# A change to a kernel

A Trainium2 kernel in raw Bass. Each change is traced through the code before it is run; then its result is given, and at the end why.

## The inputs

The reference program's inputs, by name, type and shape:

~~~text
x: float32 [16, 256, 256]
ctx_512: float32 [16, 256, 128]
L0_attn_Wq: float32 [256, 256]
L0_attn_Wk: float32 [256, 256]
L0_attn_Wv: float32 [256, 256]
L0_attn_lambda_params: float32 [4]
L0_attn_g1: float32 [256]
L0_attn_g2: float32 [16]
L0_attn_g3: float32 [256]
L0_attn_W1: float32 [256, 256]
L0_attn_W2: float32 [256, 256]
L0_xattn_Wq: float32 [256, 256]
L0_xattn_bq: float32 [256]
L0_xattn_Wk: float32 [128, 256]
L0_xattn_bk: float32 [256]
L0_xattn_Wv: float32 [128, 256]
L0_xattn_bv: float32 [256]
L0_ffn_wi: float32 [1024, 256]
L0_ffn_bi: float32 [1024]
L0_ffn_wo: float32 [256, 1024]
L0_ffn_bo: float32 [256]
L0_ffn_lora_A: float32 [8, 16, 256]
L0_ffn_lora_B: float32 [8, 1024, 16]
L0_ffn_gate_w: float32 [8, 256]
L0_ffn_gate_b: float32 [8]
~~~

## The kernel

This version passes the check below. Parts that the changes do not touch are left out, as marked.

~~~python
from contextlib import ExitStack
import numpy as np
import concourse.bass as bass
from concourse import mybir
F32 = mybir.dt.float32
F32R = mybir.dt.float32r
BF16 = mybir.dt.bfloat16
ALU = mybir.AluOpType
ACT = mybir.ActivationFunctionType
AX_X = mybir.AxisListType.X
P = 128
UNITS = 16
T = 256
TT = T // P
D = 256
KD = D // P
H, HD = 16, 16
GT = P // H
GROUPS = T // GT
# ... lines 20 to 27 left out
SLOT_FULL = 16 * (UNITS // 2)
class Unit:
    def __init__(self, pair, offset, least):
        self.pair, self.offset = pair, offset
        self.index = 2 * pair + offset
        self.slot = offset % 2
        self.turn = pair + offset // 2
        self.least = least
    def has(self, back):
        return self.least >= back
    def before(self, back):
        return Unit(self.pair, self.offset - back, self.least - back)
def nth(u, per_unit, k, loops=0):
    return u.index * per_unit + (k + loops * UNITS * per_unit)
def landed(u, dmas=1, loops=0):
    return u.turn * (16 * dmas) + 16 * dmas + loops * SLOT_FULL * dmas
def over_units(eng, units, stages):
    last = max(lag for lag, _ in stages)
    deepest = 4 if last <= 2 else 6
    assert last + 2 <= deepest and units % 2 == 0
    def step(t, pair=None):
        for lag, emit in stages:
            if pair is not None:
                emit(Unit(pair, t - lag, deepest - lag))
            elif 0 <= t - lag < units:
                emit(Unit(0, t - lag, t - lag))
    for t in range(deepest):
        step(t)
    with eng.Fori(deepest // 2, units // 2) as pair:
        for t in range(2):
            step(t, pair)
    for t in range(units, units + last):
        step(t)
def decoder(nc, x, ctx_512, Wq, Wk, Wv, lam, g1, g2, g3, W1, W2,
            xWq, xbq, xWk, xbk, xWv, xbv, wi, bi, wo, bo, lora_A, lora_B, gate_w, gate_b, out):
    assert x.shape == (UNITS, T, D)
    with ExitStack() as ctx:
        names = set()
        def sb(name, shape, dt=F32, where=ctx):
            return where.enter_context(nc.sbuf_tensor(name, shape, dt))
        def sem(name):
            assert name not in names
            names.add(name)
            return ctx.enter_context(nc.semaphore(name))
        bank = [ctx.enter_context(nc.psum_tensor(f"bank{i}", [P, 512], F32)) for i in range(8)]
# ... lines 73 to 82 left out
        lbT = pair("lbT", [P, FF])
        gwT = pair("gwT", [P, KD, P])
        identf = sb("identf", [P, P])
        identb = sb("identb", [P, P], BF16)
        g1c = sb("g1c", [P, KD])
# ... lines 88 to 94 stand in the diff
        bqbk = sb("bqbk", [P, 1])
        bqk = sb("bqk", [P, 1])
        qfac = sb("qfac", [P, 1])
        slotmask = sb("slotmask", [P, GT])
        tril = sb("tril", [P, EX, EX])
        mhalf = sb("mhalf", [P, GROUPS])
        qkv_d = nc.dram_tensor("qkv_scratch", (3, UNITS, T, D), F32).ap()
        w_d = nc.dram_tensor("attn_scratch", (UNITS, T, D), F32).ap()
        x1_d = nc.dram_tensor("x1_scratch", (UNITS, T, D), F32).ap()
        x2_d = nc.dram_tensor("x2_scratch", (UNITS, T, D), F32).ap()
# ... lines 105 to 107 left out
        with ExitStack() as a:
            n_in = sb("n_in", [P, 2, D], F32, a)
            nat = {"q": n_in}
            for key in ("k", "v", "w1", "w2", "xq"):
                nat[key] = sb("n_" + key, [P, 2, D], F32, a)
# ... lines 113 to 124 left out
            g2raw = sb("g2raw", [P, H, HD], F32, a)
# ... lines 126 to 131 left out
        s_w = {k: sem("w_" + k) for k in ("early", "late", "small")}
# ... lines 133 to 151 left out
        with ExitStack() as a:
            xin = sb("xin", [P, 2, TT, D], F32, a)
            a_st = sb("a_st", [P, 2, TT, 6], F32, a)
            a_mv = sb("a_mv", [P, 2, TT, 2], F32, a)
            a_ve = sb("a_ve", [P, 2, TT], F32, a)
            a_rs = sb("a_rs", [P, 2, TT], F32, a)
            a_xn = sb("a_xn", [P, 2, TT, D], F32, a)
            a_xT = [pair(f"a_xT{i}", [P, KD, T], a) for i in range(2)]
            a_neg = sb("a_neg", [P, 2, 512], F32, a)
            a_exp = sb("a_exp", [P, 2, 512], F32, a)
            a_elu = sb("a_elu", [P, 2, 512], F32, a)
            a_out = sb("a_out", [P, 2, TT, 3 * D], F32, a)
        a_qk, a_v, a_negd, a_expd = sem("a_qk"), sem("a_v"), sem("a_negd"), sem("a_expd")
        a_elud, a_fin, a_vcopy = sem("a_elud"), sem("a_fin"), sem("a_vcopy")
        with ExitStack() as a:
            h_k = sb("h_k", [P, 2, 512], F32, a)
            h_v = sb("h_v", [P, 2, 512], F32, a)
            h_q = sb("h_q", [P, 2, 512], F32, a)
# ... lines 170 to 185 stand in the diff
            m_x = sb("m_x", [P, 2, TT, D], F32, a)
            m_sq = sb("m_sq", [P, TT, D], F32, a)
            m_ss = sb("m_ss", [P, TT * H], F32, a)
            m_ms = sb("m_ms", [P, TT * H], F32, a)
            m_rh = sb("m_rh", [P, TT * H], F32, a)
# ... lines 191 to 235 left out
        c_cturned, c_chi, c_clo = sem("c_cturned"), sem("c_chi"), sem("c_clo")
        c_cnhi, c_cnlo = sem("c_cnhi"), sem("c_cnlo")
        c_u, c_uhi, c_ulo = sem("c_u"), sem("c_uhi"), sem("c_ulo")
        c_s, c_mxd, c_mrd, c_nbd, c_pd, c_invd = sem("c_s"), sem("c_mxd"), sem("c_mrd"), sem("c_nbd"), sem("c_pd"), sem("c_invd")
        c_pturned, c_phi, c_plo = sem("c_pturned"), sem("c_phi"), sem("c_plo")
# ... lines 241 to 246 stand in the diff
            f_ve = sb("f_ve", [P, 2, TT], F32, a)
            f_rs = sb("f_rs", [P, 2, TT], F32, a)
            f_xn = sb("f_xn", [P, 2, TT, D], F32, a)
            f_xT = [pair(f"f_xT{i}", [P, KD, T], a) for i in range(2)]
            f_lT = sb("f_lT", [P, T], F32, a)
# ... lines 252 to 271 left out
            f_h1 = sb("f_h1", [P, 2, 512], F32, a)
            f_h2 = sb("f_h2", [P, 2, 512], F32, a)
            f_hs = sb("f_hs", [P, 2, 512], F32, a)
            f_hT = [pair(f"f_hT{i}", [P, FT, T], a) for i in range(2)]
            f_y = sb("f_y", [P, 2, TT, D], F32, a)
# ... lines 277 to 283 stand in the diff
        def blocks(key, rows, k):
            return [nat[key][:, m, k * P:(k + 1) * P] for m in rows]
        jobs = []
        for k in range(KD):
            jobs.append((blocks("q", (0, 1), k) + blocks("k", (0, 1), k), wqkvT, (k, 0, 512), k))
        for k in range(KD):
            jobs.append((blocks("v", (0, 1), k), wqkvT, (k, 512, 768), k))
        for key, dst in (("w1", w1T), ("w2", w2T)):
            jobs.append((blocks(key, (0, 1), 0) + blocks(key, (0, 1), 1), dst, None, None))
# ... lines 293 to 296 left out
        for j in range(0, FT, 2):
            jobs.append((blocks("wo", (0, 1), j) + blocks("wo", (0, 1), j + 1), woT, ("rows", j), None))
# ... lines 299 to 303 left out
        def target(part, at):
            if at is None:
                return part[:, :, :].rearrange("p a b -> p (a b)")
            if at[0] == "rows":
                return part[:, at[1]:at[1] + 2, :].rearrange("p a b -> p (a b)")
# ... lines 309 to 321 stand in the diff
            loads = [(nat["q"][:, m, :], Wq.rearrange("(h e) f -> e h f", e=HD)[8 * m:8 * m + 8]) for m in range(2)]
            loads += [(nat[k], w.rearrange("(m p) f -> p m f", p=P)) for k, w in
                      (("k", Wk), ("v", Wv), ("w1", W1), ("w2", W2), ("xq", xWq), ("xk", xWk), ("xv", xWv))]
            for dst, src in loads:
                sp.dma_start(dst if len(dst.shape) < 3 else dst[:, :, :], src).then_inc(s_w["early"], 16)
            small = [(g1c[:, :], g1.rearrange("(k p) -> p k", p=P)),
# ... lines 328 to 334 stand in the diff
                     (bqc[:, :], xbq.rearrange("(k p) -> p k", p=P)),
                     (bkc[:, :], xbk.rearrange("(k p) -> p k", p=P))]
            for dst, src in small:
                sp.dma_start(dst, src, allow_slow_non_contiguous=True).then_inc(s_w["small"], 16)
            sp.wait_ge(s_gclear, 1)
# ... lines 340 to 344 left out
            for dst, src in late:
                sp.dma_start(dst, src).then_inc(s_w["late"], 16)
            assert (len(loads), len(small), len(late)) == (N_EARLY, N_SMALL, N_LATE)
            sp.wait_ge(s_foldlo, 3)
            sp.wait_ge(s_wlo, len(jobs))
            def load_x(u):
                if u.has(2):
                    sp.wait_ge(ln_norm, nth(u, 1, -1, 0))
                apart(sp)
                sp.dma_start(xin[:, u.slot], x_t[u.index]).then_inc(ln_in[u.slot], 16)
            def store_qkv(u):
                sp.wait_ge(a_fin, nth(u, 2 * 3, 6))
                sp.wait_ge(a_vcopy, nth(u, 1, 1))
                for s in range(3):
                    sp.dma_start(tiles(qkv_d[s])[u.index],
                                 a_out[:, u.slot, :, s * D:(s + 1) * D]).then_inc(a_stored[u.slot], 16)
            over_units(sp, UNITS, [(0, load_x), (2, store_qkv)])
            for i in range(2):
                sp.wait_ge(a_stored[i], 3 * SLOT_FULL)
            def regroup(u, s):
                return qkv_d[s, u.index].rearrange("(g t) (h e) -> t h g e", t=GT, e=HD)
            def load_kv(u):
                if u.has(2):
                    sp.wait_ge(h_part["k"][3], nth(u, 1, -1))
                    sp.wait_ge(h_part["v"][3], nth(u, 1, -1))
                apart(sp)
                for dst, s, landing in ((h_k, 1, h_kin), (h_v, 2, h_vin)):
                    sp.dma_start(dst[:, u.slot].rearrange("p (g e) -> p g e", e=HD), regroup(u, s)).then_inc(landing[u.slot], 16)
            def load_q(u):
                if u.has(2):
                    sp.wait_ge(h_part["q"][3], nth(u, 1, -1))
                apart(sp)
                sp.dma_start(h_q[:, u.slot].rearrange("p (g e) -> p g e", e=HD), regroup(u, 0)).then_inc(h_qin[u.slot], 16)
            def store_w(u):
                sp.wait_ge(h_wd, nth(u, 1, 1))
# ... lines 380 to 386 stand in the diff
                if u.has(2):
                    sp.wait_ge(m_n1d, nth(u, 1, -1))
                    sp.wait_ge(m_xad, nth(u, 1, -1))
                apart(sp)
                sp.dma_start(m_w[:, u.slot], tiles(w_d)[u.index]).then_inc(m_in[u.slot], 16)
                sp.dma_start(m_x[:, u.slot], x_t[u.index]).then_inc(m_in[u.slot], 16)
            def store_x1(u):
                sp.wait_ge(m_yd, nth(u, 1, 1))
                apart(sp)
                sp.dma_start(x1_t[u.index], m_y[:, u.slot]).then_inc(stored[u.slot], 16)
            over_units(sp, UNITS, [(0, load_w), (2, store_x1)])
            for i in range(2):
                sp.wait_ge(stored[i], 2 * SLOT_FULL)
            def load_xc(u):
                if u.has(2):
                    sp.wait_ge(c_xbd, nth(u, 1, -1))
                    apart(sp)
                    sp.wait_ge(ln_norm, nth(u, 1, -1, 1))
                    apart(sp)
                    sp.wait_ge(c_cnlo, nth(u, 1, -1))
                    apart(sp)
                    sp.wait_ge(c_cturned, nth(u, 1, -1))
                apart(sp)
                sp.dma_start(c_x[:, u.slot], x1_t[u.index]).then_inc(ln_in[u.slot], 16)
                sp.dma_start(c_c[:, u.slot], ctx_t[u.index]).then_inc(c_cin[u.slot], 16)
            def store_x2(u):
                sp.wait_ge(c_yd, nth(u, 2, 2))
                apart(sp)
                sp.dma_start(x2_t[u.index], c_y[:, u.slot]).then_inc(stored[u.slot], 16)
# ... lines 416 to 421 stand in the diff
                    apart(sp)
                    sp.wait_ge(f_xbd, nth(u, 1, -1))
                apart(sp)
                sp.dma_start(f_x[:, u.slot], x2_t[u.index]).then_inc(ln_in[u.slot], 16)
            def store_out(u):
                sp.wait_ge(f_yd, nth(u, 2, 2))
                apart(sp)
                sp.dma_start(out_t[u.index], f_y[:, u.slot]).then_inc(stored[u.slot], 16)
            over_units(sp, UNITS, [(0, load_x2), (4, store_out)])
            for i in range(2):
                sp.wait_ge(stored[i], 4 * SLOT_FULL)
        def product(pe, acc, left, right, first=True, last=True, skip=False):
            for n, (a, b) in enumerate(((1, 0), (0, 1), (0, 0))):
# ... lines 435 to 438 left out
        def _(pe):
            pe.wait_ge(s_const, 1)
            pe.wait_ge(s_w["early"], 16 * N_EARLY)
            for n, (blks, _, _, _) in enumerate(jobs):
                if n == EARLY:
                    pe.wait_ge(s_w["late"], 16 * N_LATE)
                if n >= 4:
                    pe.wait_ge(s_stage, n - 3)
                for i, b in enumerate(blks):
# ... lines 448 to 471 left out
            def turn(dst, tile):
                for k in range(KD):
                    for i in range(TT):
                        ins = pe.transpose(dst[:, k * T + i * P:k * T + (i + 1) * P],
# ... lines 476 to 501 left out
            over_units(pe, UNITS, [(2, project), (1, turn_x)])
            pe.wait_ge(a_elud, 2 * UNITS)
            pe.wait_ge(a_vcopy, UNITS)
            PAIRS = [(2, 0), (0, 2), (1, 1), (1, 0), (0, 1), (0, 0)]
            def grouped(acc, wide, parts):
# ... lines 507 to 529 stand in the diff
                if u.has(2):
                    pe.wait_ge(m_lo, nth(u, 1, -1))
                turn(bank[u.slot], m_a2[:, u.slot]).then_inc(m_turned, 1)
            def hidden(u):
                pe.wait_ge(m_lo, nth(u, 1, 1))
# ... lines 535 to 552 left out
            over_units(pe, UNITS, [(2, hidden), (1, turn_attn), (2, mixed)])
            pe.wait_ge(m_yd, UNITS)
            def turn_cx(u):
                pe.wait_ge(c_cin[u.slot], landed(u))
# ... lines 557 to 605 left out
            over_units(pe, UNITS, [(2, scores), (1, turn_cx), (2, turn_p), (2, value), (1, queries), (2, crossed)])
            pe.wait_ge(c_yd, 2 * UNITS)
# ... lines 608 to 612 left out
            def adapters_in(u):
# ... lines 614 to 617 left out
                for n, w in enumerate((gwT, laT)):
# ... lines 619 to 682 left out
            over_units(pe, UNITS, [(2, adapters_in), (3, hidden_a), (2, turn_logits), (4, fed(0)),
                                   (3, hidden_b), (2, turn_masks), (1, turn_f), (4, fed(1))])
        @block.scalar
        def _(act):
            act.wait_ge(s_w["small"], 16 * N_SMALL)
            for n, (blks, _, _, k) in enumerate(jobs):
# ... lines 689 to 692 left out
                act.activation(stage[:, n % 2, 0:width], bank[n % 4][:, 0:width], ACT.Copy,
                               scale=g1c[:, k:k + 1] if k is not None else 1.0).then_inc(s_stage, 1)
            act.wait_ge(s_fold, 1)
            act.activation(flat(xqT[:, :, :]), bank[4][:, :], ACT.Copy).then_inc(s_foldc, 1)
            act.activation(flat(xkT[:, :, :]), bank[5][:, 0:2 * C], ACT.Copy).then_inc(s_foldc, 1)
            act.wait_ge(s_lam, 1)
            act.activation(lexp[:, :], lprod[:, :], ACT.Exp).then_inc(s_lamexp, 1)
            act.wait_ge(s_foldm, 1)
            act.activation(flat(mT[0][:, :, :]), bank[6][:, 0:2 * C], ACT.Copy).then_inc(s_folde, 1)
            act.activation(wbkrow[:, :], bank[7][:, 0:D], ACT.Copy).then_inc(s_folde, 1)
            act.activation(bqbk[:, :], bank[7][:, D:D + 1], ACT.Copy).then_inc(s_folde, 1)
            act.activation(bqk[:, :], bank[7][:, D + 8:D + 9], ACT.Copy).then_inc(s_folde, 1)
            act.activation(xwv[0][:, :], nat["xv"][:, 0, :], ACT.Copy).then_inc(s_folde, 1)
            act.wait_ge(s_foldlo, 3)
            act.wait_ge(s_wlo, len(jobs))
            def a_split(u):
                act.wait_ge(ln_turned, nth(u, 1, 1, 0))
                if u.has(2):
                    act.wait_ge(a_v, nth(u, 1, -1))
                act.activation(flat(a_xT[u.slot][0][:, :, :]), bank[4 * u.slot][:, :], ACT.Copy).then_inc(ln_hi, 1)
            def a_exps(u):
                for i in range(TT):
                    b = bank[4 * u.slot + 1 + i]
                    act.wait_ge(a_qk, nth(u, 2, i + 1))
                    act.activation(a_neg[:, i], b[:, :], ACT.Relu, scale=-1.0).then_inc(a_negd, 1)
                    act.wait_ge(a_negd, nth(u, 2, i + 1))
                    if u.has(1):
                        act.wait_ge(a_elud, nth(u, 2, i - 1))
                    act.activation(a_exp[:, i], a_neg[:, i], ACT.Exp, scale=-1.0).then_inc(a_expd, 1)
                act.wait_ge(a_v, nth(u, 1, 1))
                if u.has(2):
                    act.wait_ge(a_stored[u.slot], u.turn * 48)
                act.activation(a_out[:, u.slot, :, 2 * D:3 * D],
                               bank[4 * u.slot + 3][:, :].rearrange("p (i d) -> p i d", i=TT),
                               ACT.Copy).then_inc(a_vcopy, 1)
            over_units(act, UNITS, [(2, a_exps), (1, a_split)])
# ... lines 729 to 767 stand in the diff
                act.wait_ge(m_in[u.slot], landed(u, 2))
                if u.has(1):
                    act.wait_ge(m_ssd, nth(u, 1, 0))
                act.activation(flat(m_sq[:, :, :]), flat(m_w[:, u.slot]), ACT.Square).then_inc(m_sqd, 1)
            def m_squares3(u):
# ... lines 773 to 778 left out
            def m_split(u):
# ... lines 780 to 782 left out
                act.activation(flat(m_aT[u.slot][0][:, :, :]), bank[u.slot][:, :], ACT.Copy).then_inc(m_hi, 1)
# ... lines 784 to 788 left out
            over_units(act, UNITS, [(1, m_squares), (2, m_gelus), (1, m_squares3), (1, m_split)])
            for i in range(2):
                act.wait_ge(stored[i], 2 * SLOT_FULL)
            def c_context(u):
# ... lines 793 to 795 left out
                act.activation(c_cT[u.slot][0][:, :], bank[1][:, 0:T], ACT.Copy).then_inc(c_chi, 1)
            def c_split(u):
# ... lines 798 to 800 left out
                act.activation(flat(c_xT[u.slot][0][:, :, :]), bank[0][:, :], ACT.Copy).then_inc(ln_hi, 1)
            def c_exps(u):
# ... lines 803 to 806 left out
                for i in range(TT):
                    act.activation(c_p[:, i], bank[3][:, i * T:(i + 1) * T], ACT.Exp, bias=c_nb[:, i:i + 1],
                                   accum_out=c_sum[:, i:i + 1]).then_inc(c_pd, 1)
            def c_psplit(u):
# ... lines 811 to 813 left out
                act.activation(flat(c_pT[0][:, :, :]), bank[4][:, :], ACT.Copy).then_inc(c_phi, 1)
            def c_osplit(u):
# ... lines 816 to 818 left out
                act.activation(c_oT[0][:, :], bank[5][:, 0:T], ACT.Copy).then_inc(c_ohi, 1)
            over_units(act, UNITS, [(1, c_context), (2, c_exps), (1, c_split), (2, c_psplit), (2, c_osplit)])
            for i in range(2):
                act.wait_ge(stored[i], 3 * SLOT_FULL)
            def f_split(u):
# ... lines 824 to 826 left out
                act.activation(flat(f_xT[u.slot][0][:, :, :]), bank[0][:, :], ACT.Copy).then_inc(ln_hi, 1)
            def f_adapters(u):
# ... lines 829 to 831 left out
                act.activation(f_lT[:, :], bank[1][:, 0:T], ACT.Copy).then_inc(f_lTd, 1)
                if u.has(2):
                    act.wait_ge(f_adm, nth(u, 3, -3))
                act.activation(f_a[:, u.slot], bank[1][:, T:2 * T], ACT.Copy).then_inc(f_ad_, 1)
            def f_exps(u):
# ... lines 837 to 839 left out
                act.activation(flat(f_ex[:, :, :]), flat(f_sh[:, :, :]), ACT.Exp).then_inc(f_exd, 1)
            def relus(u, j, ready, out_slot, done, back):
                act.wait_ge(ready, nth(u, 4, j + 1))
                if j >= 2 or u.has(1):
                    act.wait_ge(f_hsd, nth(u, 4, j - 1))
                for c in range(2):
                    f = 2 * j + c
                    ins = act.activation(out_slot[:, j % 2, c * T:(c + 1) * T], bank[4 + j][:, c * T:(c + 1) * T],
                                         ACT.Relu, bias=bic[:, f:f + 1])
                ins.then_inc(done, 1)
# ... lines 850 to 859 left out
            over_units(act, UNITS, [(2, f_adapters), (3, relus_a), (2, f_exps), (3, relus_b), (1, f_split)])
        @block.vector
        def _(dve):
# ... lines 863 to 865 left out
            dve.wait_ge(s_w["small"], 16 * N_SMALL)
            dve.tensor_tensor(lprod[:, :], lamt[:, 0:4:2], lamt[:, 1:4:2], ALU.mult).then_inc(s_lam, 1)
            dve.wait_ge(s_small, 1)
            for k in range(2):
                ins = dve.tensor_scalar(bkwide[:, k, :], onesw[:, :], bkc[:, k:k + 1], None, ALU.mult)
            ins.then_inc(s_small, 1)
            for h in range(H):
                dve.tensor_scalar(g2row[:, h, :], g2raw[:, 0, :], 1.0 - LAMBDA_INIT, None, ALU.mult)
            for n, (blks, dst, at, k) in enumerate(jobs):
                width = len(blks) * P
                dve.wait_ge(s_stage, n + 1)
                dve.tensor_copy(target(dst[0], at), stage[:, n % 2, 0:width]).then_inc(s_whi, 1)
                if n % 2:
                    dve.wait_ge(s_whi, n + 1)
                    dve.wait_ge(s_wlo, n)
                    dve.tensor_tensor(target(dst[1], at), stage[:, n % 2, 0:width],
                                      target(dst[0], at).bitcast(F32), ALU.subtract).then_inc(s_wlo, 1)
            dve.wait_ge(s_lamexp, 1)
            dve.tensor_tensor(ldiff[:, :], lexp[:, 1:2], lexp[:, 0:1], ALU.subtract).then_inc(s_lam, 1)
            dve.wait_ge(s_lam, 2)
            dve.tensor_scalar(qfac[:, :], ldiff[:, :], LAMBDA_INIT, HEAD_SCALE, ALU.subtract, ALU.mult).then_inc(s_foldlo, 1)
            dve.wait_ge(s_folde, 5)
            dve.tensor_tensor(flat(mT[1][:, :, :]), bank[6][:, 0:2 * C], flat(mT[0][:, :, :]).bitcast(F32),
                              ALU.subtract).then_inc(s_foldlo, 1)
            dve.tensor_tensor(xwv[1][:, :], nat["xv"][:, 0, :], xwv[0][:, :].bitcast(F32), ALU.subtract).then_inc(s_foldlo, 1)
            dve.wait_ge(s_foldlo, 3)
            dve.wait_ge(s_wlo, len(jobs))
            def moments(u, loops, src, st, mv):
                dve.wait_ge(ln_in[u.slot], landed(u, 1, loops))
                for i in range(TT):
                    ins = dve.bn_stats(st[:, u.slot, i, :], src[:, u.slot, i, :])
                ins.then_inc(ln_stats, 1)
                dve.wait_ge(ln_stats, nth(u, 1, 1, loops))
                apart(dve)
# ... lines 900 to 902 left out
            def normalise(u, loops, src, mv, rs, dst):
                dve.wait_ge(ln_rstd, nth(u, 1, 1, loops))
                for i in range(TT):
                    ins = dve.tensor_scalar(dst[:, u.slot, i, :], src[:, u.slot, i, :], mv[:, u.slot, i, 0:1],
                                            rs[:, u.slot, i:i + 1], ALU.subtract, ALU.mult)
                ins.then_inc(ln_norm, 1)
            def low(u, hi_done, hi, lo, src, done, loops=0):
                dve.wait_ge(hi_done, nth(u, 1, 1, loops))
                dve.tensor_tensor(lo, src, hi.bitcast(F32), ALU.subtract).then_inc(done, 1)
# ... lines 912 to 920 left out
            def a_elus(u):
                for i in range(TT):
                    dve.wait_ge(a_expd, nth(u, 2, i + 1))
                    if u.has(1):
                        dve.wait_ge(a_fin, nth(u, 6, 3 * i - 3))
                    dve.scalar_tensor_tensor(out=a_elu[:, i], in0=bank[4 * u.slot + 1 + i][:, :], scalar=0.0,
                                             in1=a_exp[:, i], op0=ALU.max, op1=ALU.add).then_inc(a_elud, 1)
            over_units(dve, UNITS, [(1, a_moments), (2, a_elus), (1, a_normalise), (1, a_low)])
            for i in range(2):
                dve.wait_ge(a_stored[i], 3 * SLOT_FULL)
            def rest(u, key, src, dst, r):
                dve.wait_ge(h_part[key][0], nth(u, 1, 1))
                if u.has(1):
                    dve.wait_ge(h_part[key][3], nth(u, 1, 0))
                dve.tensor_tensor(h_r[:, r], src, dst[:, 0], ALU.subtract).then_inc(h_part[key][1], 1)
# ... lines 936 to 967 stand in the diff
                dve.wait_ge(m_sqd, nth(u, 1, 1))
                if u.has(1):
                    dve.wait_ge(m_msd, nth(u, 1, 0))
                dve.tensor_reduce(m_ss[:, :], m_sq[:, :, :].rearrange("p i (h e) -> p (i h) e", e=HD),
                                  AX_X, ALU.add).then_inc(m_ssd, 1)
            def m_heads(u):
                dve.wait_ge(m_rhd, nth(u, 1, 1))
                wide = m_rh[:, :].rearrange("p (n o) -> p n o", o=1).broadcast_to([P, TT * H, HD])
                dve.tensor_tensor(m_n1[:, :, :].rearrange("p i (h e) -> p (i h) e", e=HD),
                                  m_w[:, u.slot].rearrange("p i (h e) -> p (i h) e", e=HD), wide, ALU.mult).then_inc(m_n1d, 1)
# ... lines 978 to 980 left out
                for i in range(TT):
                    ins = dve.tensor_tensor(m_at[:, i], m_n1[:, i], g2row[:, :, :].rearrange("p h e -> p (h e)"), ALU.mult)
                ins.then_inc(m_atd, 1)
            def m_third(u):
                dve.wait_ge(m_r3d, nth(u, 1, 1))
                dve.wait_ge(m_s3d, nth(u, 2, 2))
                for i in range(TT):
                    ins = dve.scalar_tensor_tensor(out=m_t3[:, i], in0=m_at[:, i], scalar=m_r3[:, i:i + 1],
                                                   in1=g3row[:, :], op0=ALU.mult, op1=ALU.mult)
# ... lines 990 to 992 left out
            def m_gsplit(u):
# ... lines 994 to 999 left out
                dve.tensor_tensor(lo, m_g[:, u.slot], hi.bitcast(F32), ALU.subtract).then_inc(m_glo, 1)
# ... lines 1001 to 1006 left out
            over_units(dve, UNITS, [(1, m_sums), (2, m_gsplit), (1, m_heads), (1, m_third), (1, m_low), (2, m_residual)])
# ... lines 1008 to 1023 left out
            def c_usplit(u):
# ... lines 1025 to 1029 left out
                dve.scalar_tensor_tensor(out=c_uT[u.slot][1][:, :], in0=bank[2][:, 0:T], scalar=bqk[:, 0:1],
                                         in1=c_uT[u.slot][0][:, :].bitcast(F32), op0=ALU.add,
                                         op1=ALU.subtract).then_inc(c_ulo, 1)
            def c_max(u):
# ... lines 1034 to 1042 left out
                dve.scalar_tensor_tensor(out=c_nb[:, :], in0=c_r[:, u.slot], scalar=bqbk[:, 0:1], in1=c_mr[:, :],
                                         op0=ALU.add, op1=ALU.subtract).then_inc(c_nbd, 1)
# ... lines 1045 to 1050 left out
            def c_residual(u):
# ... lines 1052 to 1056 left out
                for i in range(TT):
                    dve.scalar_tensor_tensor(out=c_y[:, u.slot, i], in0=bank[6 + u.slot][:, i * D:(i + 1) * D],
                                             scalar=c_inv[:, i:i + 1], in1=c_xb[:, u.slot, i],
                                             op0=ALU.mult, op1=ALU.add).then_inc(c_yd, 1)
            over_units(dve, UNITS, [(1, c_moments), (2, c_max), (1, c_clow), (1, c_normalise), (2, c_plow),
# ... lines 1062 to 1076 left out
                ins.then_inc(chain["sem"], 1)
                dve.wait_ge(chain["sem"], nth(u, LINKS, chain["n"]))
            def f_shift(u):
                chain["n"] = 0
                dve.wait_ge(f_lturned, nth(u, 1, 1))
                link(u, dve.tensor_tensor(f_lg[:, :, :], bank[1][:, 0:TT * P].rearrange("p (i e) -> p i e", i=TT)[:, :, 0:EX],
                                          gbrow[:, :].rearrange("p (o e) -> p o e", o=1).broadcast_to([P, TT, EX]), ALU.add))
                link(u, dve.tensor_reduce(f_mx[:, :], f_lg[:, :, :], AX_X, ALU.max))
                dve.tensor_tensor(f_sh[:, :, :], f_lg[:, :, :],
                                  f_mx[:, :].rearrange("p (i o) -> p i o", o=1).broadcast_to([P, TT, EX]),
                                  ALU.subtract).then_inc(f_top1, 1)
            def f_rank(u):
# ... lines 1089 to 1091 left out
                ins = dve.tensor_tensor(f_sc[:, :, :], f_ex[:, :, :],
                                        f_iv[:, :].rearrange("p (i o) -> p i o", o=1).broadcast_to([P, TT, EX]), ALU.mult)
                link(u, ins)
                for i in range(TT):
                    mine = f_sc[:, i, :].rearrange("p (e o) -> p e o", o=1).broadcast_to([P, EX, EX])
                    other = f_sc[:, i, :].rearrange("p (o j) -> p o j", o=1).broadcast_to([P, EX, EX])
# ... lines 1098 to 1100 left out
                for i in range(TT):
                    ins = dve.tensor_tensor(f_eq[:, i], f_eq[:, i], tril[:, :, :], ALU.mult)
# ... lines 1103 to 1110 left out
                for m in range(2):
                    for i in range(TT):
                        ins = dve.tensor_scalar(f_m[:, m, i],
                                                f_rk[:, i, :].rearrange("p (e o) -> p e o", o=1).broadcast_to([P, EX, R]),
                                                float(m), None, ALU.is_equal)
                    ins.then_inc(f_md, 1)
                link(u, dve.scalar_tensor_tensor(out=flat(f_top[:, :, :]), in0=flat(f_rk[:, :, :]), scalar=1.5,
                                                 in1=flat(f_sc[:, :, :]), op0=ALU.is_lt, op1=ALU.mult))
# ... lines 1119 to 1121 left out
                if u.has(1):
                    dve.wait_ge(f_bod, nth(u, 1, 0))
                link(u, dve.tensor_scalar(f_vs2[:, :], f_vs[:, u.slot], 2.0, None, ALU.mult))
                assert chain["n"] == LINKS
                dve.memset(f_iv[:, 0:1], 0.0).then_inc(f_top2, 1)
            def f_masked(u):
# ... lines 1128 to 1131 left out
                for m in range(2):
                    dve.tensor_tensor(f_ad[:, m], f_a[:, u.slot], bank[2][:, m * T:(m + 1) * T], ALU.mult).then_inc(f_adm, 1)
                dve.wait_ge(f_adm, nth(u, 3, 2))
                dve.tensor_tensor(f_ad[:, 1], f_ad[:, 1], f_ad[:, 0], ALU.subtract).then_inc(f_adm, 1)
# ... lines 1136 to 1141 left out
                dve.tensor_tensor(lo, flat(f_ad[:, :, :]), hi.bitcast(F32), ALU.subtract).then_inc(f_adlo, 1)
            def hidden_split(j):
                def emit(u):
# ... lines 1145 to 1150 left out
                    dve.tensor_tensor(lo, f_hs[:, j % 2], hi.bitcast(F32), ALU.subtract).then_inc(f_hlo, 1)
# ... lines 1152 to 1156 left out
            def f_residual(i):
                def emit(u):
                    dve.wait_ge(f_vkd, nth(u, 1, 1))
                    dve.wait_ge(f_o, nth(u, 2, i + 1))
                    if i == 0:
                        dve.wait_ge(f_xbd, nth(u, 1, 1))
                        if u.has(2):
                            dve.wait_ge(stored[u.slot], u.turn * 16 + 3 * SLOT_FULL)
                    dve.scalar_tensor_tensor(out=f_y[:, u.slot, i], in0=bank[3][:, i * D:(i + 1) * D],
                                             scalar=f_vk[:, u.slot, i:i + 1], in1=f_xb[:, u.slot, i],
                                             op0=ALU.mult, op1=ALU.add).then_inc(f_yd, 1)
                return emit
            over_units(dve, UNITS, [(1, f_moments), (3, f_keep), (2, f_shift), (3, hidden_split(0)), (1, f_normalise),
# ... lines 1170 to 1173 left out
        def _(pool):
            pool.memset(identf[:, :], 0.0).then_inc(s_cleared, 1)
            pool.memset(tril[:, :, :], 1.0).then_inc(s_cleared, 1)
            pool.memset(slotmask[:, :], 1.0).then_inc(s_cleared, 1)
# ... lines 1178 to 1182 left out
            pool.affine_select(out=slotmask[:, :], in_=slotmask[:, :], compare_op=ALU.is_ge, fill=0.0, base=0,
                               pattern=[[-H, GT]], channel_multiplier=1).then_inc(s_cleared, 1)
            pool.wait_ge(s_cleared, 4)
            pool.affine_select(out=slotmask[:, :], in_=slotmask[:, :], compare_op=ALU.is_gt, fill=0.0, base=H,
                               pattern=[[H, GT]], channel_multiplier=-1)
            pool.wait_ge(s_const, 1)
            pool.tensor_copy(identb[:, :], identf[:, :])
            for n, (blks, dst, at, k) in enumerate(jobs):
                if n % 2 == 0:
# ... lines 1192 to 1195 left out
                    pool.tensor_tensor(target(dst[1], at), stage[:, n % 2, 0:width],
                                       target(dst[0], at).bitcast(F32), ALU.subtract).then_inc(s_wlo, 1)
            pool.wait_ge(s_foldlo, 3)
            pool.wait_ge(s_wlo, len(jobs))
            def rstd(u, step_sem, ready, src, scale, add, tmp, out_ap, width, done, loops=0):
                pool.wait_ge(*ready)
                apart(pool)
                pool.tensor_scalar(tmp, src, scale, add, ALU.mult, ALU.add).then_inc(step_sem, 1)
                pool.wait_ge(step_sem, nth(u, 1, 1, loops))
                pool.tensor_tensor(out_ap, tmp, mhalf[:, 0:width], ALU.pow).then_inc(done, 1)
            def a_rstds(u):
# ... lines 1207 to 1210 left out
            def a_final(u):
                for i in range(TT):
                    pool.wait_ge(a_elud, nth(u, 2, i + 1))
                    if i == 0 and u.has(2):
                        pool.wait_ge(a_stored[u.slot], u.turn * 48)
                    apart(pool)
# ... lines 1217 to 1238 stand in the diff
                if u.has(1):
                    pool.wait_ge(m_n1d, nth(u, 1, 0))
                rstd(u, m_msd, (m_ssd, nth(u, 1, 1)), m_ss[:, :], 1.0 / HD, RMS_EPS, m_ms[:, :], m_rh[:, :], TT * H, m_rhd)
            def m_rthird(u):
                if u.has(1):
# ... lines 1244 to 1254 left out
            over_units(pool, UNITS, [(1, m_rheads), (1, m_rthird), (1, m_sum)])
# ... lines 1256 to 1262 left out
            def c_natural(u):
                pool.wait_ge(c_cin[u.slot], landed(u))
# ... lines 1265 to 1267 left out
                apart(pool)
                pool.tensor_scalar(hi, flat(c_c[:, u.slot]), 1.0, 0.0, ALU.mult, ALU.add).then_inc(c_cnhi, 1)
                pool.wait_ge(c_cnhi, nth(u, 1, 1))
                pool.tensor_tensor(lo, flat(c_c[:, u.slot]), hi.bitcast(F32), ALU.subtract).then_inc(c_cnlo, 1)
            def c_products(u):
# ... lines 1273 to 1275 left out
                for i in range(TT):
                    ins = pool.tensor_tensor(c_rr[:, i], c_xn[:, u.slot, i], wbkrow[:, :], ALU.mult)
# ... lines 1278 to 1280 left out
                pool.wait_ge(ln_in[u.slot], landed(u, 1, 1))
# ... lines 1282 to 1284 left out
            over_units(pool, UNITS, [(1, c_rstds), (1, c_natural), (1, c_products)])
# ... lines 1286 to 1300 left out
            def f_bias(u):
                pool.wait_ge(f_top2, nth(u, 1, 1))
                apart(pool)
                for i in range(TT):
                    ins = pool.tensor_scalar(f_bo[:, i], borow[:, :], f_vs2[:, i:i + 1], 0.0, ALU.mult, ALU.add)
                ins.then_inc(f_bod, 1)
                pool.wait_ge(f_bod, nth(u, 1, 1))
                pool.wait_ge(ln_in[u.slot], landed(u, 1, 2))
# ... lines 1309 to 1314 stand in the diff
        "L0_attn_g2", "L0_attn_g3", "L0_attn_W1", "L0_attn_W2", "L0_xattn_Wq", "L0_xattn_bq", "L0_xattn_Wk",
        "L0_xattn_bk", "L0_xattn_Wv", "L0_xattn_bv", "L0_ffn_wi", "L0_ffn_bi", "L0_ffn_wo", "L0_ffn_bo",
        "L0_ffn_lora_A", "L0_ffn_lora_B", "L0_ffn_gate_w", "L0_ffn_gate_b"]
def kernel(**inputs):
    import numpy as _np
# ... lines 1320 to 1332 left out
~~~

## The check

Each version is built for the chip and then run in the instruction-level simulator with its race detector on. The run must end, and the outputs must be finite and agree with the reference within bounds. A version can fail by a data race, a semaphore race, a deadlock, NaN or inf, wrong values, a read of memory that it has not written, or a refusal by the build. The simulator fills memory that was never written with NaN and refuses most reads of bytes that still belong to an earlier tile.

## Change 1, to the kernel above

~~~diff
--- before.py
+++ after.py
@@ -88,7 +88,6 @@
         g2row = sb("g2row", [P, H, HD])
         g3row = sb("g3row", [P, D])
         bvrow = sb("bvrow", [P, D])
-        borow = sb("borow", [P, D])
         gbrow = sb("gbrow", [P, EX])
         bic = sb("bic", [P, FT])
         wbkrow = sb("wbkrow", [P, D])
@@ -170,16 +169,18 @@
             h_kp = sb("h_kp", [P, 3, 512], BF16, a)
             h_qp = sb("h_qp", [P, 3, 512], BF16, a)
             h_vp = sb("h_vp", [P, 2, 3, 512], BF16, a)
-            h_mp = sb("h_mp", [P, 3, 512], BF16, a)
-            h_r = sb("h_r", [P, 4, 512], F32, a)
-            h_kd = sb("h_kd", [P, 2, 3, GROUPS, GT, HD], BF16, a)
-            h_qd = sb("h_qd", [P, 2, 3, GROUPS, GT, HD], BF16, a)
+            h_mp = sb("h_mp", [P, 2, 3, 512], BF16, a)
+            h_r = sb("h_r", [P, 3, 512], F32, a)
             h_w = sb("h_w", [P, 512], F32, a)
+            h_wide = sb("h_wide", [P, 2, 2, 3, GT, 512], BF16, a)
+            h_kd, h_qd = h_wide[:, 0], h_wide[:, 1]
         h_kin = [sem(f"h_kin{i}") for i in range(2)]
         h_vin = [sem(f"h_vin{i}") for i in range(2)]
         h_qin = [sem(f"h_qin{i}") for i in range(2)]
         h_part = {k: [sem(f"h_{k}_{s}") for s in ("p1", "rest", "p2", "p3")] for k in "kvqm"}
-        h_kdd, h_qdd = sem("h_kdd"), sem("h_qdd")
+        h_zeroed = sem("h_zeroed")
+        h_kdd = [sem(f"h_kdd{i}") for i in range(2)]
+        h_qdd = [sem(f"h_qdd{i}") for i in range(2)]
         h_kv, h_out, h_wd = sem("h_kv"), sem("h_out"), sem("h_wd")
         with ExitStack() as a:
             m_w = sb("m_w", [P, 2, TT, D], F32, a)
@@ -241,6 +242,7 @@
         c_o, c_ohi, c_olo = sem("c_o"), sem("c_ohi"), sem("c_olo")
         c_f, c_yd = sem("c_f"), sem("c_yd")
         with ExitStack() as a:
+            borow = sb("borow", [P, D], F32, a)
             f_x = sb("f_x", [P, 2, TT, D], F32, a)
             f_st = sb("f_st", [P, 2, TT, 6], F32, a)
             f_mv = sb("f_mv", [P, 2, TT, 2], F32, a)
@@ -277,7 +279,7 @@
         f_la, f_lTd, f_ad_, f_lturned = sem("f_la"), sem("f_lTd"), sem("f_acopied"), sem("f_lturned")
         f_top1, f_exd, f_top2, f_vsd, f_md = sem("f_top1"), sem("f_exd"), sem("f_top2"), sem("f_vsd"), sem("f_md")
         f_mT, f_adm, f_adhi, f_adlo = sem("f_mT"), sem("f_adm"), sem("f_adhi"), sem("f_adlo")
-        f_bod, f_vs2d, f_xbd = sem("f_bod"), sem("f_vs2d"), sem("f_xbd")
+        f_bod, f_xbd = sem("f_bod"), sem("f_xbd")
         f_base, f_more = sem("f_base"), sem("f_more")
         f_h1d, f_h2d, f_hsd, f_hhi, f_hlo = sem("f_h1d"), sem("f_h2d"), sem("f_hsd"), sem("f_hhi"), sem("f_hlo")
         f_vkd, f_o, f_yd = sem("f_vkd"), sem("f_o"), sem("f_yd")
@@ -309,13 +311,17 @@
             if at[0] == "flat":
                 return part[:, at[1]:at[1] + 512]
             return part[:, at[0], at[1]:at[2]]
-        N_EARLY, N_SMALL, N_LATE = 9, 10, 12
+        N_EARLY, N_SMALL, N_LATE = 9, 9, 12
         f_chain = sem("f_chain")
         s_passed = sem("waits_passed")
         def apart(eng):
             eng.sem_inc(s_passed, 1)
         def flat(ap):
             return ap.rearrange("p a b -> p (a b)")
+        def by_e(ap):
+            return ap.rearrange("p (g e) -> p e g", e=HD)
+        def in_e(ap):
+            return ap.rearrange("p (e g) -> p e g", e=HD)
         block = ctx.enter_context(nc.Block())
         @block.sync
         def _(sp):
@@ -328,7 +334,6 @@
                      (lamt[:, :], lam.rearrange("(a n) -> a n", a=1).broadcast_to([P, 4])),
                      (g3row[:, :], g3.rearrange("(a n) -> a n", a=1).broadcast_to([P, D])),
                      (bvrow[:, :], xbv.rearrange("(a n) -> a n", a=1).broadcast_to([P, D])),
-                     (borow[:, :], bo.rearrange("(a n) -> a n", a=1).broadcast_to([P, D])),
                      (gbrow[:, :], gate_b.rearrange("(a n) -> a n", a=1).broadcast_to([P, EX])),
                      (g2raw[:, 0, :], g2.rearrange("(a n) -> a n", a=1).broadcast_to([P, HD])),
                      (bic[:, :], bi.rearrange("(k p) -> p k", p=P)),
@@ -380,7 +385,24 @@
                 apart(sp)
                 sp.dma_start(w_d[u.index].rearrange("(g t) (h e) -> t h g e", t=GT, e=HD),
                              h_w[:, :].rearrange("p (g e) -> p g e", e=HD)).then_inc(stored[u.slot], 16)
-            over_units(sp, UNITS, [(0, load_kv), (1, load_q), (3, store_w)])
+            def spread(u, wide, parts, landing):
+                for t in range(GT):
+                    rows = slice(t * H, (t + 1) * H)
+                    sp.dma_start(wide[rows, u.slot, :, t, :], parts[rows]).then_inc(landing[u.slot], 16)
+            def spread_k(u):
+                sp.wait_ge(h_part["k"][3], nth(u, 1, 1))
+                if u.has(2):
+                    sp.wait_ge(h_kv, nth(u, 1, -1))
+                apart(sp)
+                spread(u, h_kd, h_kp, h_kdd)
+            def spread_q(u):
+                sp.wait_ge(h_part["q"][3], nth(u, 1, 1))
+                if u.has(2):
+                    sp.wait_ge(h_out, nth(u, 1, -1))
+                apart(sp)
+                spread(u, h_qd, h_qp, h_qdd)
+            sp.wait_ge(h_zeroed, UNITS)
+            over_units(sp, UNITS, [(0, load_kv), (0, load_q), (2, spread_q), (1, spread_k), (4, store_w)])
             for i in range(2):
                 sp.wait_ge(stored[i], 1 * SLOT_FULL)
             def load_w(u):
@@ -416,6 +438,7 @@
             over_units(sp, UNITS, [(0, load_xc), (2, store_x2)])
             for i in range(2):
                 sp.wait_ge(stored[i], 3 * SLOT_FULL)
+            sp.dma_start(borow[:, :], bo.rearrange("(a n) -> a n", a=1).broadcast_to([P, D])).then_inc(s_w["small"], 16)
             def load_x2(u):
                 if u.has(2):
                     sp.wait_ge(ln_norm, nth(u, 1, -1, 2))
@@ -507,23 +530,23 @@
                 for g in range(GROUPS):
                     for n, (a, b) in enumerate(PAIRS):
                         ins = pe.matmul(acc[:, g * HD:(g + 1) * HD],
-                                        wide[:, a, g].rearrange("p t e -> p (t e)"),
+                                        wide[:, a].rearrange("p t c -> p (t c)")[:, g:GT * 512:GROUPS],
                                         parts[:, b, g * HD:(g + 1) * HD],
                                         start=n == 0, stop=n == len(PAIRS) - 1)
                 return ins
             def heads_kv(u):
-                pe.wait_ge(h_kdd, nth(u, 3, 3))
+                pe.wait_ge(h_kdd[u.slot], landed(u, GT))
                 pe.wait_ge(h_part["v"][3], nth(u, 1, 1))
                 if u.has(2):
                     pe.wait_ge(h_part["m"][1], nth(u, 1, -1))
                 grouped(bank[u.slot], h_kd[:, u.slot], h_vp[:, u.slot]).then_inc(h_kv, 1)
             def heads_out(u):
-                pe.wait_ge(h_qdd, nth(u, 3, 3))
+                pe.wait_ge(h_qdd[u.slot], landed(u, GT))
                 pe.wait_ge(h_part["m"][3], nth(u, 1, 1))
                 if u.has(2):
                     pe.wait_ge(h_wd, nth(u, 1, -1))
-                grouped(bank[2 + u.slot], h_qd[:, u.slot], h_mp).then_inc(h_out, 1)
-            over_units(pe, UNITS, [(3, heads_out), (2, heads_kv)])
+                grouped(bank[2 + u.slot], h_qd[:, u.slot], h_mp[:, u.slot]).then_inc(h_out, 1)
+            over_units(pe, UNITS, [(2, heads_kv), (3, heads_out)])
             pe.wait_ge(h_wd, UNITS)
             def turn_attn(u):
                 pe.wait_ge(m_a2d, nth(u, 1, 1))
@@ -729,39 +752,39 @@
             for i in range(2):
                 act.wait_ge(a_stored[i], 3 * SLOT_FULL)
             def part1(key, dst, src):
-                act.activation(dst[:, 0], src, ACT.Copy).then_inc(h_part[key][0], 1)
+                act.activation(dst, src, ACT.Copy).then_inc(h_part[key][0], 1)
             def part2(u, key, dst, r):
                 act.wait_ge(h_part[key][1], nth(u, 1, 1))
                 act.activation(dst[:, 1], h_r[:, r], ACT.Copy).then_inc(h_part[key][2], 1)
             def kv_parts(u):
                 act.wait_ge(h_kin[u.slot], landed(u))
                 if u.has(1):
-                    act.wait_ge(h_kdd, nth(u, 3, 0))
-                part1("k", h_kp, h_k[:, u.slot])
+                    act.wait_ge(h_kdd[u.before(1).slot], landed(u.before(1), GT))
+                part1("k", in_e(h_kp[:, 0]), by_e(h_k[:, u.slot]))
                 act.wait_ge(h_vin[u.slot], landed(u))
                 if u.has(2):
                     act.wait_ge(h_kv, nth(u, 1, -1))
-                part1("v", h_vp[:, u.slot], h_v[:, u.slot])
+                part1("v", h_vp[:, u.slot, 0], h_v[:, u.slot])
                 part2(u, "k", h_kp, 0)
                 part2(u, "v", h_vp[:, u.slot], 1)
             def q_parts(u):
                 act.wait_ge(h_qin[u.slot], landed(u))
                 if u.has(1):
-                    act.wait_ge(h_qdd, nth(u, 3, 0))
-                part1("q", h_qp, h_q[:, u.slot])
-                part2(u, "q", h_qp, 2)
+                    act.wait_ge(h_qdd[u.before(1).slot], landed(u.before(1), GT))
+                part1("q", in_e(h_qp[:, 0]), by_e(h_q[:, u.slot]))
+                part2(u, "q", h_qp, 0)
             def m_parts(u):
                 act.wait_ge(h_kv, nth(u, 1, 1))
-                if u.has(1):
-                    act.wait_ge(h_out, nth(u, 1, 0))
-                part1("m", h_mp, bank[u.slot][:, :])
-                part2(u, "m", h_mp, 3)
+                if u.has(2):
+                    act.wait_ge(h_out, nth(u, 1, -1))
+                part1("m", h_mp[:, u.slot, 0], bank[u.slot][:, :])
+                part2(u, "m", h_mp[:, u.slot], 2)
             def w_copy(u):
                 act.wait_ge(h_out, nth(u, 1, 1))
                 if u.has(1):
                     act.wait_ge(stored[u.before(1).slot], landed(u.before(1)))
                 act.activation(h_w[:, :], bank[2 + u.slot][:, :], ACT.Copy).then_inc(h_wd, 1)
-            over_units(act, UNITS, [(1, kv_parts), (2, q_parts), (3, w_copy), (2, m_parts)])
+            over_units(act, UNITS, [(4, w_copy), (1, kv_parts), (1, q_parts), (2, m_parts)])
             for i in range(2):
                 act.wait_ge(stored[i], 1 * SLOT_FULL)
             def m_squares(u):
@@ -936,32 +959,16 @@
             def part3(u, key, dst, r):
                 dve.wait_ge(h_part[key][2], nth(u, 1, 1))
                 dve.tensor_tensor(dst[:, 2], h_r[:, r], dst[:, 1], ALU.subtract).then_inc(h_part[key][3], 1)
-            def spread(u, key, wide, src, done):
-                for part, ready in enumerate((0, 2, 3)):
-                    dve.wait_ge(h_part[key][ready], nth(u, 1, 1))
-                    for t in range(GT):
-                        ins = dve.tensor_scalar(wide[:, part, :, t, :],
-                                                src[:, part].rearrange("p (g e) -> p g e", e=HD),
-                                                slotmask[:, t:t + 1], None, ALU.mult)
-                    ins.then_inc(done, 1)
-            def spread_k(u):
-                if u.has(2):
-                    dve.wait_ge(h_kv, nth(u, 1, -1))
-                spread(u, "k", h_kd[:, u.slot], h_kp, h_kdd)
-            def spread_q(u):
-                if u.has(2):
-                    dve.wait_ge(h_out, nth(u, 1, -1))
-                spread(u, "q", h_qd[:, u.slot], h_qp, h_qdd)
             def k_part3(u):
                 part3(u, "k", h_kp, 0)
             def q_part3(u):
-                part3(u, "q", h_qp, 2)
+                part3(u, "q", h_qp, 0)
             def m_rest(u):
                 dve.wait_ge(h_kv, nth(u, 1, 1))
-                rest(u, "m", bank[u.slot][:, :], h_mp, 3)
+                rest(u, "m", bank[u.slot][:, :], h_mp[:, u.slot], 2)
             def m_part3(u):
-                part3(u, "m", h_mp, 3)
-            over_units(dve, UNITS, [(2, q_part3), (2, spread_q), (2, m_rest), (1, k_part3), (2, m_part3), (1, spread_k)])
+                part3(u, "m", h_mp[:, u.slot], 2)
+            over_units(dve, UNITS, [(1, k_part3), (1, q_part3), (2, m_rest), (2, m_part3)])
             for i in range(2):
                 dve.wait_ge(stored[i], 1 * SLOT_FULL)
             def m_sums(u):
@@ -1217,22 +1224,29 @@
                     for lo, hi, fac in ((0, P, HEAD_SCALE), (P, D, qfac[:, 0:1]), (D, 2 * D, 1.0)):
                         pool.tensor_scalar(a_out[:, u.slot, i, lo:hi], a_elu[:, i, lo:hi], -1.0, fac,
                                            ALU.add, ALU.mult).then_inc(a_fin, 1)
-            over_units(pool, UNITS, [(1, a_rstds), (2, a_final)])
+            ZEROS = 2 * 2 * 3 * GT * 512 // UNITS
+            wide_flat = h_wide[:, :, :, :, :, :].rearrange("p a s n t c -> p (a s n t c)")
+            def h_zero(u):
+                apart(pool)
+                pool.memset(wide_flat[:, bass.ds(u.index * ZEROS, ZEROS)].bitcast(F32), 0.0).then_inc(h_zeroed, 1)
+            over_units(pool, UNITS, [(1, a_rstds), (2, a_final), (2, h_zero)])
             for i in range(2):
                 pool.wait_ge(a_stored[i], 3 * SLOT_FULL)
             def rest(u, key, src, dst, r):
                 pool.wait_ge(h_part[key][0], nth(u, 1, 1))
-                if u.has(1):
-                    pool.wait_ge(h_part[key][3], nth(u, 1, 0))
-                pool.tensor_tensor(h_r[:, r], src, dst[:, 0], ALU.subtract).then_inc(h_part[key][1], 1)
+                if key == "q":
+                    pool.wait_ge(h_part["k"][3], nth(u, 1, 1))
+                elif u.has(1):
+                    pool.wait_ge(h_part["q" if key == "k" else "v"][3], nth(u, 1, 0))
+                pool.tensor_tensor(r, src, dst, ALU.subtract).then_inc(h_part[key][1], 1)
             def h_rests(u):
-                rest(u, "k", h_k[:, u.slot], h_kp, 0)
-                rest(u, "v", h_v[:, u.slot], h_vp[:, u.slot], 1)
+                rest(u, "k", by_e(h_k[:, u.slot]), in_e(h_kp[:, 0]), in_e(h_r[:, 0]))
+                rest(u, "v", h_v[:, u.slot], h_vp[:, u.slot, 0], h_r[:, 1])
                 pool.wait_ge(h_part["v"][2], nth(u, 1, 1))
                 pool.tensor_tensor(h_vp[:, u.slot, 2], h_r[:, 1], h_vp[:, u.slot, 1], ALU.subtract).then_inc(h_part["v"][3], 1)
             def h_qrest(u):
-                rest(u, "q", h_q[:, u.slot], h_qp, 2)
-            over_units(pool, UNITS, [(1, h_rests), (2, h_qrest)])
+                rest(u, "q", by_e(h_q[:, u.slot]), in_e(h_qp[:, 0]), in_e(h_r[:, 0]))
+            over_units(pool, UNITS, [(1, h_rests), (1, h_qrest)])
             for i in range(2):
                 pool.wait_ge(stored[i], 1 * SLOT_FULL)
             def m_rheads(u):
@@ -1309,6 +1323,7 @@
                 if u.has(2):
                     pool.wait_ge(f_yd, nth(u, 2, -2))
                 pool.tensor_tensor(flat(f_xb[:, u.slot]), flat(f_bo[:, :, :]), flat(f_x[:, u.slot]), ALU.add).then_inc(f_xbd, 1)
+            pool.wait_ge(s_w["small"], 16 * (N_SMALL + 1))
             over_units(pool, UNITS, [(1, f_rstds), (3, f_sums(0)), (3, f_sums(1)), (3, f_sums(2)), (3, f_sums(3)),
                                      (2, f_bias)])
 _INS = ["x", "ctx_512", "L0_attn_Wq", "L0_attn_Wk", "L0_attn_Wv", "L0_attn_lambda_params", "L0_attn_g1",
~~~

### Trace

1. Hunks in order.
- `borow` leaves the persistent buffers.
- `h_mp` gains two slots, `h_r` shrinks to three rows, and `h_kd`, `h_qd` become views of one `h_wide`, allocated last. `h_zeroed` is new, and `h_kdd`, `h_qdd` become per-slot pairs.
- `borow` joins the f-phase stack; `f_vs2d` goes.
- N_SMALL is 9; helpers `by_e`, `in_e`.
- The small list loses `borow`.
- SP: `spread_k`, `spread_q` become DMAs (GT per unit), a wait on `h_zeroed`, new lags.
- SP: a late `borow` DMA on `s_w["small"]`.
- PE: `grouped` takes a strided stationary operand and new waits.
- ACT: permuted `part1`, two-slot `h_mp`, new lags.
- DVE: spreads removed.
- Pool: `h_zero` in the a-phase, new `rest` waits.
- Pool: a wait for `16 * (N_SMALL + 1)`.

2. Space. Old `h_kd` plus `h_qd`: 2 * (2*3*32*8*16*2) = 98304 bytes per partition. New `h_wide`: 2*2*3*8*512*2 = 98304. `h_mp` adds 3072, `h_r` drops 2048, and the persistent `borow` drops 1024. The h-phase total is unchanged. The f-phase gains 1024 and loses 1024 below it. No space failure.

3. Small loads. The old list had ten entries and one is removed, giving nine, as N_SMALL says. The late load raises the count to 16*10, and Pool waits for exactly that before the f-phase loop, where `f_bias` reads `borow`. The DMA follows `stored[i] >= 3 * SLOT_FULL`, which depends on `c_yd` of all units, and so on the c-phase inputs feeding it. This closes on the printed lines.

4. Spread DMAs. `wide[rows, u.slot, :, t, :]` is [16, 3, 512], as is `parts[rows]`. Eight DMAs each add 16. `landed(u, GT)` is turn*128 + 128: unit 0 asks 128, unit 2 asks 256 on slot 0, unit 15 asks 1024 on slot 1. Does a second group on one semaphore overlap the first? `spread_k(u)` waits `h_kv` for u-2, and `heads_kv(u-2)` waited the full landing, so no. Each wait asks for every increment issued so far.

5. Layout. `in_e(h_kp[:, 0])` stores column e*32 + g. `grouped` takes columns g, g+32, and so on up to 4096, which are 128 columns ordered (t, e). That equals the old (t, e) order for group g. Row block t is filled only in column block t, so all other cells must be zero. The old code wrote them through `slotmask`; the new code relies on `h_zero` alone.

6. Deadlock. At SP step t the order is load_kv(t), load_q(t), spread_q(t-2), spread_k(t-1), store_w(t-4). Load_kv(t) needs k and v part 3 of t-2, made at step t-1 elsewhere. ACT `kv_parts(t-1)` waits the k spread of t-2, which SP issued at its step t-1. `q_parts(t-1)` waits the q spread of t-2, which needs `h_out` of t-4, and that is PE's work of step t-1. `w_copy(t-4)` waits store_w(t-5), one step back. Pool's q rest waits k part 3 of the same unit; DVE does k_part3 first, and ACT's kv_parts precedes q_parts. No cycle.

7. Reuse of `h_r[:, 0]`: k's rest waits q part 3 of the previous unit, and q's waits k part 3 of this one. `h_mp[:, u.slot]` rewrites wait `h_out` of u-2. Row 2 of `h_r` is guarded by `m` part 3 of u-1 in DVE's `rest`. All closed.

8. `h_zero` writes `h_wide` during the a-phase. Which a-phase buffers share its bytes? Both phases allocate through a closed `with ExitStack() as a`, with no persistent allocation printed between them (the lines from `xin` to `h_q` are all printed), so both start at one base B. A-phase offsets in bytes: `xin` 4096, `a_st` 96, `a_mv` 32, `a_ve` 16, `a_rs` 16, `a_xn` 4096, `a_xT` 4 * 2048 = 8192, `a_neg`, `a_exp`, `a_elu` 3 * 4096 = 12288. Sum 28832. `a_out` is 2*2*768*4 = 12288, so it occupies B+28832 to B+41120.

9. H-phase before `h_wide`: `h_k`, `h_v`, `h_q` 12288; `h_kp` 3072; `h_qp` 3072; `h_vp` 6144; `h_mp` 6144; `h_r` 6144; `h_w` 2048. Sum 38912. So `h_wide` starts at B+38912, which is 2208 bytes below the end of `a_out`. Padding of the two 16-byte tensors would only raise the end of `a_out`.

10. Which unit touches the overlap? ZEROS is 49152/16 = 3072 bf16, or 6144 bytes per unit. `h_zero` for unit 0 covers B+38912 to B+45056 and alone covers the overlap. In `a_out` that is slot 1, i = 1, which spans B+38048 to B+41120. Its V columns `2 * D:3 * D` lie at B+40096 to B+41120, entirely inside the memset.

11. Is the memset of unit 0 ordered with ACT's write of those V columns for unit 1? Pool at t=2 issues a_rstds(1), a_final(0), h_zero(0). ACT at t=3 runs `a_exps` for unit 1: it waits `a_qk`, `a_negd`, `a_elud`, `a_v`, and for unit 1 `has(2)` is false in the prologue (least = 1), so there is no `a_stored` wait. These waits reach Pool at most through the rstd of unit 1, issued before `h_zero(0)`. `h_zeroed` is waited only by SP at the start of the h-phase. `apart(pool)` only increments a semaphore and makes no one wait. So the Pool memset and the ACT copy to `a_out[:, 1, 1, 512:768]` are unordered writes to the same bytes. Could `a_final(1)` order them? It follows the memset on Pool, but ACT waits on no `a_fin` before this copy.

12. Values would suffer as well. Units 3, 5, up to 15 write slot 1 of `a_out` after the only zeroing of these bytes. At the h-phase they hold q, k, v results in `h_wide[:, 0, 0, 0]` at t = 0, 1 and part of 2. The spread DMA refills only rows t*16 to t*16+15, so `heads_kv` multiplies leftover data in the off-diagonal rows of slot 0.

13. Other places: the preparation buffers are finished before Pool's waits `s_foldlo` 3 and `s_wlo`, which precede `h_zero`. The memset bitcast has 3072 bf16, an even count, and each start is a multiple of 6144 bytes. The allocator itself is not printed; the overlap rests on the stack reuse of freed space.

14. Ranking: the unordered pair of step 11 arises in the first a-phase units on every schedule, since no wait connects it. The lost zeros of step 12 would show only later, in the h-phase. The forecast is a data race between Pool's `h_zero(0)` and ACT's V copy of unit 1 into `a_out`.

Verdict before the run: it fails with a data race (chance of passing: 7 in 100).

### Result

The version failed with a data race.

~~~text
RaceCondition: Single-core race (core 0)
WRITE(a_out) without proper synchronization with prior op WRITE(h_wide) which is Pool instruction #33, but this WRITE is only synchronized with Pool instructions through #26.
Prior Instruction I-9127 :  PL Memset out=[dt.float32@h_wide_set:[[24576, 128], [1, 1536]]] mode=Const constant=0  update:S[h_zeroed]++1
Current Instruction I-6479 : ACT Activation wait:S[a_v]>=2 out=[dt.float32@a_out_set+2048:[[3072, 128], [768, 2], [1, 256]]] in=[dt.float32@bank7_set:[[512, 128], [1, 512]], 0, 1, 0] func=ActivationFunctionType.Copy  update:S[a_vcopy]++1
~~~

## Trying a fix

Steps 8 to 11 found it: Pool #33 is the unit 0 memset into `h_wide`, the ACT write at `a_out_set+2048` is unit 1's V copy, synchronized only through Pool #26. The repair can clear the shared bytes after `a_stored`; shifting `h_wide` would cost space. Step 12 is cured too.

~~~diff
--- before.py
+++ after.py
@@ -402,5 +402,5 @@
                 apart(sp)
                 spread(u, h_qd, h_qp, h_qdd)
-            sp.wait_ge(h_zeroed, UNITS)
+            sp.wait_ge(h_zeroed, UNITS + 1)
             over_units(sp, UNITS, [(0, load_kv), (0, load_q), (2, spread_q), (1, spread_k), (4, store_w)])
             for i in range(2):
@@ -1225,12 +1225,14 @@
                         pool.tensor_scalar(a_out[:, u.slot, i, lo:hi], a_elu[:, i, lo:hi], -1.0, fac,
                                            ALU.add, ALU.mult).then_inc(a_fin, 1)
-            ZEROS = 2 * 2 * 3 * GT * 512 // UNITS
+            SHARED = 3072
+            ZEROS = (2 * 2 * 3 * GT * 512 - SHARED) // UNITS
             wide_flat = h_wide[:, :, :, :, :, :].rearrange("p a s n t c -> p (a s n t c)")
             def h_zero(u):
                 apart(pool)
-                pool.memset(wide_flat[:, bass.ds(u.index * ZEROS, ZEROS)].bitcast(F32), 0.0).then_inc(h_zeroed, 1)
+                pool.memset(wide_flat[:, bass.ds(u.index * ZEROS + SHARED, ZEROS)].bitcast(F32), 0.0).then_inc(h_zeroed, 1)
             over_units(pool, UNITS, [(1, a_rstds), (2, a_final), (2, h_zero)])
             for i in range(2):
                 pool.wait_ge(a_stored[i], 3 * SLOT_FULL)
+            pool.memset(wide_flat[:, 0:SHARED].bitcast(F32), 0.0).then_inc(h_zeroed, 1)
             def rest(u, key, src, dst, r):
                 pool.wait_ge(h_part[key][0], nth(u, 1, 1))
~~~

The first 6144 bytes of `h_wide`, more than the about 2200 shared, are now cleared only after every store from `a_out` has landed. The other 46080 elements split into 16 even pieces of 2880, all beyond `a_out`. SP counts 17 increments before any spread. No space is added and no wait cycle appears. The remaining risk is a fault in the new h-phase or the late `borow` load that the early stop hid. Chance of passing: 81 in 100.

The patched version passed the check.

The passing run confirms the cure in the simulator; the patched version was not run on a chip. The memset of the shared bytes now follows both `a_stored` waits, and SP's count includes it. Given up is the overlap of those 6144 bytes' clearing with the a-phase, though only about 2200 of them are shared; the other 16 memsets stay there. Step 12's lost zeros, mended by the same line, were not tested alone.

## Why change 1 failed

The rule is in the Trainium skill: engines run in parallel and synchronize only through semaphores. Before the change, the h-phase writers waited for both `a_stored[i]` to reach `3 * SLOT_FULL`, so nothing wrote the later buffers while `a_out` was in use. A chip would be harmed too: later slot 1 units refill bytes zeroed once, and `heads_kv` takes them for zeros (not run).

The trace in hindsight. The forecast was right. Steps 8 to 11 decided it and hold: the two layouts (padding aside), the overlap and the missing wait all recount correctly. The size of `a_xT`, in the trace and in the fix, rests on `pair`, whose definition is left out, and step 11's bound on Pool rests on left-out waits of other engines; the message's Pool #26 bears out that bound. Step 12's list starts at unit 3, though Pool's `a_final(1)` also writes slot 1 after `h_zero(0)`; its lost zeros were not run, and the patched version no longer has that fault. The allocator doubt in step 13 is settled in favour of the overlap. The passing run also supports the closures of steps 2 to 7 in the simulator; that of step 3 rests in part on c-phase lines that are left out, not on printed lines alone.

To carry over. When a buffer of a later phase is written during an earlier phase whose buffers may share its bytes, add up both layouts in bytes and find what orders each overlapping pair of accesses of which at least one is a write; also check that no later unit overwrites bytes initialised only once.
